# A change to a kernel

A Trainium2 kernel in Tile for eight cores. Each change is traced through the code before it is run; then its result is given, and at the end why.

## The inputs

From the reference program:

~~~python
kernel_name = 'mk_seq_postln_d1_jaxref_r4_4009cc'
~~~

The reference program's inputs, by name, type and shape, before any split over the cores:

~~~text
L0_attn_x: bfloat16 [2, 4096, 256]
L0_attn_sin: bfloat16 [1024, 16]
L0_attn_cos: bfloat16 [1024, 16]
L0_attn_decay: bfloat16 [16, 2, 1]
L0_attn_Wq: bfloat16 [256, 256]
L0_attn_Wv: bfloat16 [256, 256]
L0_attn_Wo: bfloat16 [256, 256]
L0_attn_Wg: bfloat16 [256, 256]
L0_attn_ln_g: bfloat16 [256]
L0_attn_ln_b: bfloat16 [256]
L0_ffn_gate_W: bfloat16 [256, 8]
L0_ffn_W1: bfloat16 [8, 256, 512]
L0_ffn_b1: bfloat16 [8, 512]
L0_ffn_W2: bfloat16 [8, 512, 256]
L0_ffn_b2: bfloat16 [8, 256]
~~~

## The kernel

This version passes the check below.

~~~python
import itertools
import numpy as np
import ml_dtypes
import concourse.bass as bass
import concourse.libnrt as libnrt
import concourse.replica_groups as rgroups
from concourse import mybir
F = mybir.dt.float32
B = mybir.dt.bfloat16
I32 = mybir.dt.int32
U32 = mybir.dt.uint32
ACT = mybir.ActivationFunctionType
ALU = mybir.AluOpType
AX = mybir.AxisListType
C = 56
CP = 64
CH = [2, 2, 2, 2]
EPS = 1e-5
_A = [("id", 128), ("hm", 32), ("bit", 7), ("one", 1), ("e8", 8)]
_B = [("dg", 128), ("off", 128), ("tri", 128), ("io", 64), ("id2", 128)]
def _offsets(spec):
    o, n = {}, 0
    for k, w in spec:
        o[k] = slice(n, n + w)
        n += w
    return o, n
def _tables():
    p = np.arange(128)
    v = {
        "id": np.eye(128),
        "hm": np.stack([(j * 8 + p // 16)[:, None] == np.arange(16)[None] for j in range(2)], 1).reshape(128, 32),
        "bit": np.stack([((127 - p) >> b) & 1 for b in range(7)], 1),
        "one": np.full((128, 1), 1.0 / 256),
        "e8": np.tile(np.arange(8), (128, 1)),
        "dg": np.eye(128) - 1.0 / 256,
        "off": np.full((128, 128), -1.0 / 256),
        "tri": p[:, None] < p[None, :],
        "io": np.tile(np.where(np.arange(64) < C, np.arange(64) + 1, 300), (128, 1)),
        "id2": 2 * np.eye(128),
    }
    return [np.concatenate([np.asarray(v[k], np.float32) for k, _ in s], 1).astype(ml_dtypes.bfloat16) for s in (_A, _B)]
def _carry_masks():
    m = np.zeros((8, 128, 3, 8), np.float32)
    for r in range(8):
        for k in range(3):
            s = r % 4 - 1 - k
            if s >= 0:
                m[r, :, k, (r // 4) * 4 + s] = 1.0
    return m.reshape(8, 128 * 24)
def _phys(arm, r):
    return libnrt.logical_to_physical_core_id(arm.logical - arm.logical % 8 + r, arm.node_id_4)
def _mask(arm, s, r):
    return rgroups.get_dma_mask_from_physical(_phys(arm, s), _phys(arm, r))
def input_shard_spec():
    return {"L0_attn_x": ("core_a", ("core_b", "hbm"), None)}
def kernel(tc, ins, outs):
    nc = tc.nc
    V, S, G, T = nc.vector, nc.scalar, nc.gpsimd, nc.tensor
    x = ins["L0_attn_x"]
    out = outs[0]
    pid = nc.gpsimd.partition_id()
    ta, tb = _tables()
    ca_d = nc.inline_tensor(ta)
    cb_d = nc.inline_tensor(tb)
    msk_d = nc.inline_tensor(_carry_masks())
    (oa, na), (ob_, nb_) = _offsets(_A), _offsets(_B)
    N8 = len(CH)
    with tc.sbuf_pool(name="sb", bufs=1) as sb, tc.sbuf_pool(name="wk", bufs=3) as wk, \
            tc.psum_pool(name="ps", bufs=2) as ps:
        eall = sb.tile([128, 8, 2], F, name="eall")
        every = sb.tile([128, 8, 8 * 256], B, name="every")
        xt = sb.tile([128, 8, 256], B, name="xt")
        csa = sb.tile([128, na], B, name="csa")
        csb = sb.tile([128, nb_], B, name="csb")
        K = {k: csa[:, s] for k, s in oa.items()}
        K.update({k: csb[:, s] for k, s in ob_.items()})
        dec = sb.tile([128, 32], B, name="dec")
        wr = {n: sb.tile([128, 2, 256], B, name="r" + n) for n in ("Wv", "Wq", "Wg", "Wo")}
        rows = sb.tile([36, 128], B, name="rows")
        gw = sb.tile([128, 2, 8], B, name="gw")
        b2r = sb.tile([64, 256], B, name="b2r")
        cmask = sb.tile([128, 3, 8], F, name="cmask")
        W1 = sb.tile([128, 8, 2, 512], B, name="W1")
        W2 = sb.tile([128, 8, 4, 256], B, name="W2")
        def wload(eng, n):
            eng.dma_start(wr[n][:], ins["L0_attn_" + n][:].rearrange("(k p) d -> p k d", p=128))
        nc.sync.dma_start(dec[:], ins["L0_attn_decay"][:].rearrange("h a b -> (h a b)").unsqueeze(0).to_broadcast([128, 32]))
        nc.scalar.dma_start(csa[:], ca_d[:])
        nc.sync.dma_start(xt[:, 0:4], x[0, 0:512, :].rearrange("(b p) d -> p b d", p=128))
        nc.scalar.dma_start(xt[:, 4:8], x[0, 512:1024, :].rearrange("(b p) d -> p b d", p=128))
        wload(nc.sync, "Wv")
        wload(nc.scalar, "Wq")
        wload(nc.sync, "Wg")
        nc.scalar.dma_start(csb[:], cb_d[:])
        wload(nc.sync, "Wo")
        nc.sync.dma_start(rows[0:32], ins["L0_ffn_b1"][:].rearrange("e (c p) -> (e c) p", p=128))
        nc.sync.dma_start(rows[32:34], ins["L0_attn_ln_g"][:].rearrange("(c p) -> c p", p=128))
        nc.sync.dma_start(rows[34:36], ins["L0_attn_ln_b"][:].rearrange("(c p) -> c p", p=128))
        nc.sync.dma_start(gw[:], ins["L0_ffn_gate_W"][:].rearrange("(k p) e -> p k e", p=128))
        ident = K["id"]
        E = mybir.EngineType
        sbt = lambda n, shp, dt=F: sb.tile(shp, dt, name=n)
        mh, warm, wz = sbt("mh", [128, 1]), sbt("warm", [128, 1]), sbt("wz", [128, 512], B)
        sq, fb, R, Q = sbt("sq", [128, 10, 16]), sbt("fb", [128, 7, 16]), sbt("R", [128, 4, 16]), sbt("Q", [128, 8, 16])
        Pb, zb = sbt("Pb", [128, 8, 16], B), sbt("zb", [128, 2, 16], B)
        lamc, lk, tmp16, eloc = sbt("lamc", [128, 2]), sbt("lk", [128, 2]), sbt("tmp16", [128, 2, 16]), sbt("eloc", [128, 2])
        tl, tk = sbt("tl", [128, 2, 16]), sbt("tk", [128, 2, 16])
        coef, cols, gb, nb1 = sbt("coef", [128, 2, 8]), sbt("cols", [128, 36]), sbt("gb", [128, 4]), sbt("nb1", [128, 32])
        WoG, WoB, Ig = (sbt(n, [128, 2, 264], B) for n in ("WoG", "WoB", "Ig"))
        ones, gsn, e8 = sbt("ones", [128, 128], B), sbt("gsn", [128, 8]), sbt("e8", [128, 8])
        xT = sbt("xT", [128, 2, 1024], B)
        wT = {n: sbt("t" + n, [128, 2, 256], B) for n in ("Wv", "Wq", "Wg")}
        most = sbt("most", [128, 1])
        mall = sbt("mall", [128, 8, 1])
        every2 = nc.dram_tensor("every2", [N8, 8, 128, 512], B)
        one1, cnt = sbt("one1", [128, 1], B), sbt("cnt", [1, 64])
        st = sbt("st", [128, 2, 1024])
        carry = sbt("carry", [128, 2])
        hTs = [sbt("hT%d" % i, [128, 4, 2, CP], B) for i in range(8)]
        hm = K["hm"].rearrange("p (j h) -> p j h", j=2)
        bits = K["bit"].unsqueeze(2).to_broadcast([128, 7, 16])
        lam0 = dec[:].rearrange("p (h a) -> p h a", a=2)[:, :, 1]
        def bank(tag, shp, dt=F):
            return ps.tile(shp, dt, name=tag, bufs=3 if tag == "fa" else 1 if tag == "po" else 2)
        def rsq(o, v, shp):
            V.tensor_scalar(o, v, EPS, None, ALU.add)
            G.tensor_tensor(o, o, mh[:].to_broadcast(shp), ALU.pow)
        def cp(eng, dst, src):
            if eng is S:
                S.copy(dst, src)
            else:
                eng.tensor_copy(dst, src)
        def transposes(dst, srcs, eng, tag):
            p = bank(tag, [128, 4, 128], B)
            for i, s_ in enumerate(srcs):
                T.transpose(p[:, i], s_, ident)
            cp(eng, dst, p[:, 0:len(srcs)])
        def wtrans(n, eng, tag):
            transposes(wT[n][:].rearrange("p k (c q) -> p k c q", q=128).rearrange("p k c q -> p (k c) q"),
                       [wr[n][:, c, k * 128:k * 128 + 128] for k in range(2) for c in range(2)], eng, tag)
        def transposes2(b0, eng, tag):
            p = bank(tag, [128, 2, 2, 128], B)
            for k in range(2):
                for b in range(2):
                    T.transpose(p[:, k, b], xt[:, b0 + b, k * 128:k * 128 + 128], ident)
            cp(eng, xT[:, :, b0 * 128:b0 * 128 + 256], p[:].rearrange("p k b q -> p k (b q)"))
        with tc.collective(replica_groups=[list(range(8))], shared_outs=[eall[:], every[:], mall[:], every2[:]], sems=8) as cc:
          with tc.manual_schedule(engines={E.PE, E.DVE, E.Activation, E.Pool, E.SP}):
            V.memset(wz[:], 0.0)
            G.memset(warm[:], 0.0)
            S.activation(warm[:], warm[:], ACT.Tanh)
            pw = bank("ph", [128, 512])
            for _ in range(8):
                T.matmul(pw[:], wz[:, 0:128], wz[:], start=True, stop=True)
            G.memset(b2r[:], 0.0)
            G.dma_start(cmask[:].rearrange("p a b -> p (a b)"), msk_d[bass.ds(pid, 1), :].rearrange("o (p c) -> (o p) c", p=128))
            for b in range(2):
                nc.sync.dma_start(b2r[b * 32:b * 32 + 8], ins["L0_ffn_b2"][:])
            G.memset(mh[:], -0.5)
            G.memset(ones[:], -1.0)
            G.memset(one1[:], 1.0)
            G.memset(most[:], 0.0)
            G.memset(Ig[:], 0.0)
            for h in hTs:
                G.memset(h[:, :, :, C:], 0.0)
            V.tensor_tensor(sq[:, 1], lam0, lam0, ALU.mult)
            V.tensor_copy(sq[:, 0], lam0)
            V.memset(Q[:, 7], 1.0)
            for b in range(1, 4):
                V.tensor_tensor(sq[:, b + 1], sq[:, b], sq[:, b], ALU.mult)
            V.scalar_tensor_tensor(fb[:, 0:4], sq[:, 0:4], 1.0, bits[:, 0:4], ALU.subtract, ALU.mult)
            V.tensor_tensor(sq[:, 5], sq[:, 4], sq[:, 4], ALU.mult)
            V.tensor_scalar(fb[:, 0:4], fb[:, 0:4], 1.0, None, ALU.add)
            V.tensor_tensor(sq[:, 6], sq[:, 5], sq[:, 5], ALU.mult)
            V.tensor_tensor(R[:, 0:2], fb[:, 0:2], fb[:, 2:4], ALU.mult)
            V.tensor_tensor(sq[:, 7], sq[:, 6], sq[:, 6], ALU.mult)
            V.scalar_tensor_tensor(fb[:, 4:7], sq[:, 4:7], 1.0, bits[:, 4:7], ALU.subtract, ALU.mult)
            V.tensor_tensor(sq[:, 8], sq[:, 7], sq[:, 7], ALU.mult)
            V.tensor_copy(Q[:, 6], sq[:, 7])
            V.tensor_scalar(fb[:, 4:7], fb[:, 4:7], 1.0, None, ALU.add)
            V.tensor_tensor(sq[:, 9], sq[:, 8], sq[:, 8], ALU.mult)
            V.tensor_tensor(Q[:, 4:6], Q[:, 6:8], sq[:, 8].unsqueeze(1).to_broadcast([128, 2, 16]), ALU.mult)
            V.tensor_tensor(R[:, 0:2], R[:, 0:2], fb[:, 4:6], ALU.mult)
            V.tensor_tensor(R[:, 2], R[:, 0], fb[:, 6], ALU.mult)
            V.tensor_tensor(Q[:, 0:4], Q[:, 4:8], sq[:, 9].unsqueeze(1).to_broadcast([128, 4, 16]), ALU.mult)
            V.tensor_tensor(R[:, 3], R[:, 1], R[:, 2], ALU.mult)
            V.tensor_tensor(tl[:], hm, sq[:, 0].unsqueeze(1).to_broadcast([128, 2, 16]), ALU.mult)
            V.tensor_tensor(Pb[:], Q[:], R[:, 3].unsqueeze(1).to_broadcast([128, 8, 16]), ALU.mult)
            transposes2(0, S, "py")
            wtrans("Wv", S, "ph")
            zp = bank("fa", [128, 2, 16])
            for k in range(2):
                for j in range(8):
                    T.matmul(zp[:, k], xt[:, j, k * 128:k * 128 + 128], Pb[:, j], start=j == 0, stop=j == 7)
            V.tensor_copy(zb[:], zp[:])
            wtrans("Wq", S, "py")
            ep = bank("fa", [128, 2, 16])
            for j in range(2):
                for k in range(2):
                    T.matmul(ep[:, j], wT["Wv"][:, k, j * 128:j * 128 + 128], zb[:, k], start=k == 0, stop=k == 1)
            V.tensor_tensor(tmp16[:], ep[:], hm, ALU.mult)
            V.tensor_reduce(eloc[:], tmp16[:], AX.X, ALU.add)
            inc = cc.remote_dma_broadcast_einops(eall[:], eloc[:], remote_sem=cc.sems[0], repeat="R p f -> S p R f")
            cc.wait_inc(cc.sems[0], inc, acquire=[eall[:]])
            wtrans("Wg", S, "ph")
            pc = bank("py", [128, 4, 128], B)
            T.transpose(pc[:, 0, 0:36], rows[:], ident[0:36, 0:36])
            po = bank("ph", [128, 4, 128], B)
            for k in range(2):
                for c in range(2):
                    T.transpose(po[:, k * 2 + c], wr["Wo"][:, c, k * 128:k * 128 + 128], ident)
            V.tensor_reduce(lamc[:], tl[:], AX.X, ALU.add)
            V.tensor_tensor(tk[:], hm, sq[:, 9].unsqueeze(1).to_broadcast([128, 2, 16]), ALU.mult)
            V.tensor_copy(cols[:], pc[:, 0, 0:36])
            V.tensor_reduce(lk[:], tk[:], AX.X, ALU.add)
            V.tensor_scalar(gb[:], cols[:, 32:36], 0.5, None, ALU.mult)
            V.tensor_tensor(lk[:], lk[:], lk[:], ALU.mult)
            for j in range(2):
                V.scalar_tensor_tensor(coef[:, j], cmask[:, 2], lk[:, j:j + 1], cmask[:, 1], ALU.mult, ALU.add)
            for j in range(2):
                V.scalar_tensor_tensor(coef[:, j], coef[:, j], lk[:, j:j + 1], cmask[:, 0], ALU.mult, ALU.add)
            pg = bank("py", [128, 2, 8])
            for k in range(2):
                for c in range(2):
                    T.matmul(pg[:, k], wr["Wo"][:, c, k * 128:k * 128 + 128], gw[:, c], start=c == 0, stop=c == 1)
            def fold(w, o):
                for k in range(2):
                    sc = gb[:, o + k:o + k + 1]
                    S.activation(w[:, k, 0:256], po[:, 2 * k:2 * k + 2].rearrange("p a b -> p (a b)"), ACT.Copy, scale=sc)
                    S.activation(w[:, k, 256:264], pg[:, k], ACT.Copy, scale=sc)
            for k in range(2):
                G.tensor_copy(Ig[:, k, k * 128:k * 128 + 128], ident)
                G.tensor_copy(Ig[:, k, 256:264], gw[:, k])
            G.tensor_scalar(nb1[:], cols[:, 0:32], -1.0, None, ALU.mult)
            G.tensor_copy(e8[:], K["e8"])
            for e, h in enumerate(hTs):
                G.tensor_copy(h[:, :, :, C], cols[:, e * 4:e * 4 + 4].unsqueeze(2).to_broadcast([128, 4, 2]))
            D = [dict() for _ in CH]
            first = [sum(CH[:i]) for i in range(N8)]
            def recv_carry():
                ct = sb.tile([128, 2, 8], F, name="ct")
                V.tensor_tensor(ct[:], eall[:].rearrange("p r j -> p j r"), coef[:], ALU.mult)
                V.tensor_reduce(carry[:], ct[:], AX.X, ALU.add)
                V.tensor_copy(W1[:, 0, 0, 0:2], eall[:, 0])
                for e in range(0, 8, 2):
                    for k in range(2):
                        nc.sync.dma_start(W1[:, e:e + 2, k], ins["L0_ffn_W1"][e:e + 2, k * 128:k * 128 + 128, :].rearrange("e p h -> p e h"))
                    nc.sync.dma_start(W2[:, e:e + 2], ins["L0_ffn_W2"][e:e + 2].rearrange("e (c p) d -> p e c d", p=128))
            def pre(ci):
                d = D[ci]
                NB, b0 = CH[ci], first[ci]
                n = NB * 128
                ts = slice(b0 * 128, b0 * 128 + n)
                tg = ("fa", "ph", "py", "fa")[ci]
                if ci:
                    transposes2(b0, S, tg)
                    yield
                pgt = bank(tg, [128, 2, n])
                for j in range(2):
                    for k in range(2):
                        T.matmul(pgt[:, j], wT["Wg"][:, k, j * 128:j * 128 + 128], xT[:, k, ts], start=k == 0, stop=k == 1)
                g2 = sb.tile([128, 2, n], B, name="g2_%d" % ci)
                th = wk.tile([128, 2, n], B, name="th", bufs=2)
                S.activation(th[:], pgt[:], ACT.Tanh, scale=0.5)
                d["g2"] = g2
                d["cx"] = cx = sb.tile([128, NB, 264], F, name="cx_%d" % ci)
                yield
                V.scalar_tensor_tensor(g2[:], th[:], 1.0, pgt[:], ALU.add, ALU.mult)
                yield
                for b in range(NB):
                    pb = bank(tg, [128, 264])
                    for j in range(2):
                        T.matmul(pb[:], xT[:, j, (b0 + b) * 128:(b0 + b) * 128 + 128], Ig[:, j], start=j == 0, stop=False)
                    for j in range(2):
                        T.matmul(pb[:], g2[:, j, b * 128:b * 128 + 128], WoB[:, j], start=False, stop=j == 1)
                    S.copy(cx[:, b], pb[:])
                    yield
            def front(ci):
                d = D[ci]
                NB, b0 = CH[ci], first[ci]
                n = NB * 128
                ts = slice(b0 * 128, b0 * 128 + n)
                g2, cx = d["g2"], d["cx"]
                def proj(w):
                    p = ps.tile([128, 2, n], F, name="fa", bufs=3)
                    for j in range(2):
                        for k in range(2):
                            T.matmul(p[:, j], wT[w][:, k, j * 128:j * 128 + 128], xT[:, k, ts], start=k == 0, stop=k == 1)
                    return p
                y = wk.tile([128, 2, n], B, name="y", bufs=2)
                z1 = wk.tile([128, 2, n], B, name="z1", bufs=2)
                sy = wk.tile([128, 2, n], B, name="sy", bufs=2)
                pv = proj("Wv")
                for j in range(2):
                    ini = carry[:, j:j + 1] if ci == 0 else st[:, j, b0 * 128 - 1:b0 * 128]
                    V.tensor_tensor_scan(st[:, j, ts], lamc[:, j:j + 1].to_broadcast([128, n]), pv[:, j], ini, ALU.mult, ALU.add)
                yield
                pq = proj("Wq")
                V.tensor_tensor(y[:], pq[:], st[:, :, ts], ALU.mult)
                yield
                pcn = ps.tile([128, 2, n], F, name="fa", bufs=3)
                for j in range(2):
                    for k in range(2):
                        T.matmul(pcn[:, j], K["dg"] if k == j else K["off"], y[:, k], start=k == 0, stop=k == 1)
                S.activation(sy[:], pcn[:], ACT.Square)
                V.tensor_tensor(z1[:], pcn[:], g2[:], ALU.mult)
                yield
                pst = ps.tile([128, NB], F, name="fa", bufs=3)
                for b in range(NB):
                    for j in range(2):
                        T.matmul(pst[:, b:b + 1], sy[:, j, b * 128:b * 128 + 128], K["one"], start=j == 0, stop=j == 1)
                ry = wk.tile([128, NB], F, name="ry")
                rsq(ry[:], pst[:], [128, NB])
                pas = []
                for b in range(NB):
                    pa = ps.tile([128, 264], F, name="fa", bufs=3)
                    for j in range(2):
                        T.matmul(pa[:], z1[:, j, b * 128:b * 128 + 128], WoG[:, j], start=j == 0, stop=j == 1)
                    pas.append(pa)
                yield
                r = wk.tile([128, NB, 264], F, name="r", bufs=2)
                mv = wk.tile([128, NB, 2], F, name="mv")
                lg = wk.tile([128, NB, 8], F, name="lg")
                bst = wk.tile([128, NB, V.BN_STATS_DIM], F, name="bst")
                for b in range(NB):
                    V.scalar_tensor_tensor(r[:, b], pas[b][:], ry[:, b:b + 1], cx[:, b], ALU.mult, ALU.add)
                for b in range(NB):
                    V.bn_stats(bst[:, b], r[:, b, 0:256])
                for b in range(NB):
                    V.bn_aggr(mv[:, b], bst[:, b])
                for b in range(NB):
                    V.scalar_tensor_tensor(lg[:, b], gsn[:], mv[:, b, 0:1], r[:, b, 256:264], ALU.mult, ALU.add)
                r1 = wk.tile([128, NB], F, name="r1")
                rsq(r1[:], mv[:, :, 1], [128, NB])
                m8 = wk.tile([128, NB, 8], F, name="m8")
                i8 = wk.tile([128, NB, 8], U32, name="i8")
                for b in range(NB):
                    V.max(m8[:, b], lg[:, b])
                for b in range(NB):
                    V.max_index(i8[:, b], m8[:, b], lg[:, b])
                ix = wk.tile([128, NB, 2], F, name="ix")
                V.tensor_copy(ix[:], i8[:, :, 0:2])
                M = wk.tile([128, NB, 2, 8], F, name="M")
                V.tensor_tensor(M[:], e8[:].unsqueeze(1).unsqueeze(1).to_broadcast([128, NB, 2, 8]),
                                ix[:].unsqueeze(3).to_broadcast([128, NB, 2, 8]), ALU.is_equal)
                mk = wk.tile([128, NB, 8], B, name="mk")
                V.tensor_tensor(mk[:], M[:, :, 0], M[:, :, 1], ALU.add)
                yield
                prk2 = ps.tile([128, 2, NB, 8], F, name="fa", bufs=3)
                prk = prk2[:, 0]
                T.matmul(prk.rearrange("p a b -> p (a b)"), K["tri"], mk[:].rearrange("p a b -> p (a b)"), start=True, stop=True)
                T.matmul(prk2[0:1, 1].rearrange("p a b -> p (a b)"), one1[:], mk[:].rearrange("p a b -> p (a b)"), start=True, stop=True)
                rkb = wk.tile([128, NB, 8], B, name="rkb")
                V.scalar_tensor_tensor(rkb[:], prk, 1.0, mk[:], ALU.add, ALU.mult)
                S.copy(cnt[:, b0 * 8:(b0 + NB) * 8], prk2[0:1, 1].rearrange("p a b -> p (a b)"))
                nm = wk.tile([128, NB], F, name="nm")
                V.scalar_tensor_tensor(nm[:], mv[:, :, 0], -1.0, r1[:], ALU.mult, ALU.mult)
                x1 = wk.tile([128, NB, 256], B, name="x1", bufs=4)
                for b in range(NB):
                    S.activation(x1[:, b], r[:, b, 0:256], ACT.Identity, bias=nm[:, b:b + 1], scale=r1[:, b:b + 1])
                io = K["io"].unsqueeze(1).to_broadcast([128, 8, CP])
                Sds = []
                for b in range(NB):
                    Sd = wk.tile([128, 8, CP], B, name="Sd")
                    V.tensor_tensor(Sd[:], io, rkb[:, b].unsqueeze(2).to_broadcast([128, 8, CP]), ALU.is_equal)
                    Sds.append(Sd)
                Sw = wk.tile([128, NB, 8, CP], B, name="Sw", bufs=4)
                XS = [wk.tile([128, 8, NB, C], B, name="XS%d" % k) for k in range(2)]
                ST = wk.tile([128, NB, 4, 128], B, name="ST", bufs=4)
                d.update(x1=x1, XS=XS, ST=ST)
                yield
                for b in range(NB):
                    Sd = Sds[b]
                    for k in range(2):
                        px = ps.tile([128, 8, C], F, name="fa", bufs=3)
                        T.matmul(px[:], x1[:, b, k * 128:k * 128 + 128], Sd[:, :, 0:C], start=True, stop=True)
                        cp(S if k else V, XS[k][:, :, b], px[:])
                    yield
                bc8 = lambda a: a.unsqueeze(2).to_broadcast([128, NB, 8])
                d8 = wk.tile([128, NB, 8], F, name="d8")
                V.tensor_tensor(d8[:], m8[:], m8[:, :, 0:1].to_broadcast([128, NB, 8]), ALU.subtract)
                V.tensor_tensor(d8[:], d8[:], bc8(r1[:]), ALU.mult)
                ex = wk.tile([128, NB, 8], F, name="ex")
                S.activation(ex[:], d8[:], ACT.Exp)
                Z = wk.tile([128, NB], F, name="Z")
                V.tensor_reduce(Z[:], ex[:], AX.X, ALU.add)
                den = wk.tile([128, NB], F, name="den")
                V.scalar_tensor_tensor(den[:], Z[:], 1e-8, ex[:, :, 0], ALU.mult, ALU.add)
                V.tensor_tensor(den[:], den[:], ex[:, :, 1], ALU.add)
                V.reciprocal(den[:], den[:])
                w12 = wk.tile([128, NB, 2], F, name="w12")
                V.tensor_tensor(w12[:], ex[:, :, 0:2], den[:].unsqueeze(2).to_broadcast([128, NB, 2]), ALU.mult)
                V.tensor_tensor(M[:], M[:], w12[:].unsqueeze(3).to_broadcast([128, NB, 2, 8]), ALU.mult)
                cw = wk.tile([128, NB, 8], F, name="cw")
                V.tensor_tensor(cw[:], M[:, :, 0], M[:, :, 1], ALU.add)
                for b in range(NB):
                    G.tensor_tensor(Sw[:, b], Sds[b][:], cw[:, b].unsqueeze(2).to_broadcast([128, 8, CP]), ALU.mult)
                G.tensor_copy(Sw[:, :, :, C], cw[:])
                cwb = wk.tile([128, NB, 32], B, name="cwb", bufs=4)
                G.memset(cwb[:], 0.0)
                G.tensor_copy(cwb[:, :, 0:8], cw[:])
                co = wk.tile([128, NB, 8], B, name="co", bufs=4)
                G.tensor_scalar(co[:], rkb[:], float(C), None, ALU.is_gt)
                G.tensor_tensor(co[:], co[:], cw[:], ALU.mult)
                d.update(Sw=Sw, cwb=cwb, co=co)
                yield
            def scatter(ci):
                d, NB = D[ci], CH[ci]
                ST, Sw, cwb = d["ST"], d["Sw"], d["cwb"]
                for b in range(NB):
                    transposes(ST[:, b], [Sw[:, b, 2 * q:2 * q + 2].rearrange("p a b -> p (a b)") for q in range(4)], S, "fa")
                    yield
                pct = ps.tile([32 * NB, 128], B, name="fa", bufs=3)
                T.transpose(pct[:], cwb[:].rearrange("p a b -> p (a b)"), ident)
                d["cwT"] = wk.tile([32 * NB, 128], B, name="cwT", bufs=4)
                S.copy(d["cwT"][:], pct[:])
                yield
            def first_layer(ci, e):
                d, NB = D[ci], CH[ci]
                if e == 0:
                    d["ye"] = wk.tile([128, 4, NB, 256], B, name="ye", bufs=4)
                w = NB * C
                ph = ps.tile([128, 4, w], F, name="ph")
                for c in range(4):
                    for k in range(2):
                        T.matmul(ph[:, c], W1[:, e, k, c * 128:c * 128 + 128], d["XS"][k][:, e].rearrange("p a b -> p (a b)"), start=k == 0, stop=k == 1)
                V.tensor_tensor(hTs[e][:, :, 0:NB, 0:C], ph[:].rearrange("p c (b s) -> p c b s", s=C),
                                nb1[:, e * 4:e * 4 + 4].unsqueeze(2).unsqueeze(3).to_broadcast([128, 4, NB, C]), ALU.max)
            def second_layer(ci, q, blocks, eng):
                d = D[ci]
                n = len(blocks)
                py = ps.tile([128, n, 256], F, name="py")
                for b in blocks:
                    for c in range(4):
                        for i in range(2):
                            T.matmul(py[i * 64:i * 64 + 64, b - blocks[0]], hTs[2 * q + i][:, c, b], W2[:, 2 * q + i, c], start=c == 0, stop=c == 3)
                cp(eng, d["ye"][:, q, blocks[0]:blocks[0] + n], py[:])
            def combine(ci, blocks, tag, dst=None):
                d = D[ci]
                n, g0 = len(blocks), first[ci] + blocks[0]
                last = n < CH[ci]
                if dst is not None:
                    ob = dst
                elif ci < 2:
                    ob = wk.tile([128, n, 256], B, name="ob")[:]
                    d["ob"] = ob
                else:
                    ob = every[:, 0, g0 * 256:(g0 + n) * 256].rearrange("p (b d) -> p b d", d=256)
                mv2 = wk.tile([128, n, 2], F, name="mv2")
                po2 = bank(tag, [128, n, 256])
                for k, b in enumerate(blocks):
                    T.matmul(po2[:, k], K["id2"], d["x1"][:, b], start=True, stop=False)
                    T.matmul(po2[:, k], d["cwT"][b * 32:b * 32 + 32], b2r[b * 32:b * 32 + 32], start=False, stop=False)
                    for q in range(4):
                        T.matmul(po2[:, k], d["ST"][:, b, q], d["ye"][:, q, b], start=False, stop=q == 3)
                    bst = wk.tile([128, V.BN_STATS_DIM], F, name="bst2")
                    V.bn_stats(bst[:], po2[:, k])
                    V.bn_aggr(mv2[:, k], bst[:])
                    yield
                r2 = wk.tile([128, n], F, name="r2")
                rsq(r2[:], mv2[:, :, 1], [128, n])
                yield
                if last:
                    V.tensor_scalar(ob[:, 0, :], po2[:, 0], mv2[:, 0, 0:1], r2[:, 0:1], ALU.subtract, ALU.mult)
                else:
                    nm2 = wk.tile([128, n], F, name="nm2")
                    V.scalar_tensor_tensor(nm2[:], mv2[:, :, 0], -1.0, r2[:], ALU.mult, ALU.mult)
                    for k in range(n):
                        S.activation(ob[:, k, :], po2[:, k], ACT.Identity, bias=nm2[:, k:k + 1], scale=r2[:, k:k + 1])
                yield
            def store(g0, n):
                for a_ in range(2):
                    dst = out[a_].rearrange("(r b p) d -> p r b d", r=4, p=128)
                    src = every[:, a_ * 4:a_ * 4 + 4].rearrange("p r (b d) -> p r b d", d=256)
                    for b in range(g0, g0 + n):
                        nc.sync.dma_start(dst[:, :, b], src[:, :, b])
            sems = iter(cc.sems[1:])
            def send(ci, blocks):
                d = D[ci]
                n, g0 = len(blocks), first[ci] + blocks[0]
                cs = slice(g0 * 256, (g0 + n) * 256)
                sem = next(sems)
                if ci < 2:
                    inc = cc.remote_dma_broadcast_einops(every[:, :, cs], d["ob"].rearrange("p a b -> p (a b)"), remote_sem=sem, repeat="R p f -> S p R f")
                    cc.wait_inc(sem, inc, acquire=[every[:, :, cs]])
                    store(g0, n)
                    return
                for arm in tc.SwitchCoreId([E.Pool, E.SP], n=128):
                    rk_ = arm.logical % 8
                    if rk_:
                        a = libnrt.CoreAddress.from_physical(_phys(arm, 0))
                        cc.remote_dma(every[:, rk_, cs], every[:, 0, cs], remote_sem=sem,
                                      pid=a.pnc, routing_id=a.rid, dma_engine_mask=_mask(arm, rk_, 0))
                    else:
                        cc.wait_entry_barrier(synchronizes=[])
                        tot = sum(bin(_mask(arm, s, 0)).count("1") for s in range(1, 8))
                        cc.wait_inc(sem, tot, acquire=[every[:, :, cs]])
                        store(g0, n)
            def tell():
                V.tensor_reduce(most[0:1], cnt[:], AX.X, ALU.max)
                sem = next(sems)
                inc = cc.remote_dma_broadcast_einops(mall[:], most[:], remote_sem=sem, repeat="R p f -> S p R f")
                cc.wait_inc(sem, inc, acquire=[mall[:]])
                full = sbt("full", [1, 1], I32)
                V.tensor_reduce(full[:], mall[0:1].rearrange("p r f -> p (r f)"), AX.X, ALU.max)
                return full
            def spill(cis):
                one = lambda nm, shp, dt=B: wk.tile(shp, dt, name=nm, bufs=1)
                xo, coT, row, ho, aT = (one(nm, [128, n_, 4, 128]) for nm, n_ in (("xo", 2), ("coT", 1), ("row", 1), ("ho", 4), ("aT", 2)))
                pair = [(D[ci], b) for ci in cis for b in range(CH[ci])]
                px = [bank("py", [128, 4, 128], B) for _ in range(2)]
                pc_ = bank("ph", [128, 4, 128], B)
                for n_, (d, b) in enumerate(pair):
                    for k in range(2):
                        T.transpose(px[k][:, n_], d["x1"][:, b, k * 128:k * 128 + 128], ident)
                    T.transpose(pc_[0:8, n_], d["co"][:, b], ident)
                for k in range(2):
                    V.tensor_copy(xo[:, k], px[k][:])
                V.tensor_copy(coT[0:8, 0], pc_[0:8])
                acc = [bank("fa", [128, 4, 128]) for _ in range(2)]
                for e in range(8):
                    pw_ = bank("fa", [128, 4, 128])
                    T.matmul(pw_[:], ident[0:8, e:e + 1].to_broadcast([8, 128]), coT[0:8, 0], start=True, stop=True)
                    V.tensor_copy(row[:, 0], pw_[:])
                    for c in range(4):
                        ph_ = bank("ph", [128, 4, 128])
                        for k in range(2):
                            T.matmul(ph_[:], W1[:, e, k, c * 128:c * 128 + 128], xo[:, k], start=k == 0, stop=k == 1)
                        V.scalar_tensor_tensor(ho[:, c], ph_[:], nb1[:, e * 4 + c:e * 4 + c + 1], row[:, 0], ALU.max, ALU.mult)
                    for c in range(4):
                        for k in range(2):
                            T.matmul(acc[k][:], W2[:, e, c, k * 128:k * 128 + 128], ho[:, c], start=e == 0 and c == 0, stop=e == 7 and c == 3)
                for k in range(2):
                    V.tensor_copy(aT[:, k], acc[k][:])
                for n_, (d, b) in enumerate(pair):
                    pb_ = bank("py", [128, 2, 128], B)
                    for k in range(2):
                        T.transpose(pb_[:, k], aT[:, k, n_], ident)
                    x1b = d["x1"][:, b]
                    V.scalar_tensor_tensor(x1b, pb_[:].rearrange("p a b -> p (a b)"), 0.5, x1b, ALU.mult, ALU.add)
            def step(g, n=1):
                for _ in range(n):
                    if next(g, g) is g:
                        return False
                return True
            def drain(g):
                while step(g):
                    pass
            pres = [pre(i) for i in range(N8)]
            fronts = [front(i) for i in range(N8)]
            step(pres[0])
            fold(WoB, 2)
            fold(WoG, 0)
            pe = bank("py", [128, 8])
            for k in range(2):
                T.matmul(pe[:], ones[:], gw[:, k], start=k == 0, stop=k == 1)
            V.tensor_copy(gsn[:], pe[:])
            recv_carry()
            step(fronts[0])
            step(fronts[0])
            step(pres[0])
            step(pres[1])
            step(pres[1])
            step(fronts[0])
            step(pres[0], 2)
            step(fronts[0])
            step(pres[1], 2)
            step(pres[2], 2)
            step(fronts[0])
            step(pres[1])
            step(fronts[0])
            step(fronts[0], 2)
            step(fronts[0])
          if True:
            drain(fronts[0])
            scat = [scatter(i) for i in range(N8)]
            both = [0, 1]
            todo = []
            lag = None
            fill = itertools.chain(pres[1], fronts[1], pres[2], scat[0], fronts[2], pres[3], scat[1], fronts[3], scat[2], scat[3])
            def work():
                if todo:
                    if isinstance(todo[0], tuple):
                        send(*todo.pop(0))
                    elif not step(todo[0]):
                        todo.pop(0)
                        work()
            for ci in range(N8):
                drain(pres[ci])
                drain(fronts[ci])
                for q in range(4):
                    for i in range(2):
                        first_layer(ci, 2 * q + i)
                        step(fill, 2)
                        if ci == N8 - 1:
                            work()
                    if lag:
                        second_layer(*lag, both if lag[0] < N8 - 1 else [0], S)
                        if lag[1] == 3:
                            drain(scat[lag[0]])
                            todo += [combine(lag[0], both, "po"), (lag[0], both)]
                    lag = (ci, q)
                    step(fill, 2)
                    work()
            for t in todo:
                send(*t) if isinstance(t, tuple) else drain(t)
            z = N8 - 1
            full = tell()
            second_layer(z, 3, [0], S)
            drain(scat[z])
            c0, c1 = combine(z, [0], "fa"), combine(z, [1], "fa")
            for q in range(4):
                second_layer(z, q, [1], V if q % 2 else S)
                step(c0)
            send(z, [0])
            drain(c1)
            send(z, [1])
            full = nc.values_load(full[:], min_val=0, max_val=128)
            with tc.If(full > C, preferred_fallthrough_block=True):
                spill([0, 1])
                spill([2, 3])
                sem, inc = next(sems), 0
                for ci in range(N8):
                    ob = wk.tile([128, 2, 256], B, name="ob")
                    drain(combine(ci, both, "po", ob[:]))
                    inc += cc.remote_dma_broadcast_einops(every2[ci], ob[:].rearrange("p a b -> p (a b)"), remote_sem=sem, repeat="R p f -> S R p f")
                cc.wait_inc(sem, inc, acquire=[every2[:]])
                for ci in range(N8):
                    for r_ in range(8):
                        t0 = (r_ % 4) * 1024 + ci * 256
                        nc.sync.dma_start(out[r_ // 4, t0:t0 + 256, :].rearrange("(b p) d -> p b d", p=128), every2[ci, r_].rearrange("p (b d) -> p b d", d=256))
~~~

## The check

Each version is built for the chip and then run in the instruction-level simulator with its race detector on. The run must end, and the outputs must be finite and agree with the reference within bounds. A version can fail by a data race, a semaphore race, a deadlock, NaN or inf, wrong values, a read of memory that it has not written, or a refusal by the build. The simulator fills memory that was never written with NaN and refuses most reads of bytes that still belong to an earlier tile. Tile gives a tile its slot at its first write; tiles of one tag take their slots in the order in which the code first writes them, while other ready work may be reordered; a deadlock over slots is found when the kernel is built.

## Change 1, to the kernel above

~~~diff
--- before.py
+++ after.py
@@ -121,7 +121,7 @@
         bits = K["bit"].unsqueeze(2).to_broadcast([128, 7, 16])
         lam0 = dec[:].rearrange("p (h a) -> p h a", a=2)[:, :, 1]
         def bank(tag, shp, dt=F):
-            return ps.tile(shp, dt, name=tag, bufs=3 if tag == "fa" else 1 if tag == "po" else 2)
+            return ps.tile(shp, dt, name=tag, bufs=1 if tag in ("po", "fb") else 2)
         def rsq(o, v, shp):
             V.tensor_scalar(o, v, EPS, None, ALU.add)
             G.tensor_tensor(o, o, mh[:].to_broadcast(shp), ALU.pow)
@@ -268,7 +268,7 @@
                 V.scalar_tensor_tensor(g2[:], th[:], 1.0, pgt[:], ALU.add, ALU.mult)
                 yield
                 for b in range(NB):
-                    pb = bank(tg, [128, 264])
+                    pb = bank("fa" if ci > 1 else tg, [128, 264])
                     for j in range(2):
                         T.matmul(pb[:], xT[:, j, (b0 + b) * 128:(b0 + b) * 128 + 128], Ig[:, j], start=j == 0, stop=False)
                     for j in range(2):
@@ -282,7 +282,7 @@
                 ts = slice(b0 * 128, b0 * 128 + n)
                 g2, cx = d["g2"], d["cx"]
                 def proj(w):
-                    p = ps.tile([128, 2, n], F, name="fa", bufs=3)
+                    p = ps.tile([128, 2, n], F, name="fa", bufs=2)
                     for j in range(2):
                         for k in range(2):
                             T.matmul(p[:, j], wT[w][:, k, j * 128:j * 128 + 128], xT[:, k, ts], start=k == 0, stop=k == 1)
@@ -298,14 +298,14 @@
                 pq = proj("Wq")
                 V.tensor_tensor(y[:], pq[:], st[:, :, ts], ALU.mult)
                 yield
-                pcn = ps.tile([128, 2, n], F, name="fa", bufs=3)
+                pcn = ps.tile([128, 2, n], F, name="fa", bufs=2)
                 for j in range(2):
                     for k in range(2):
                         T.matmul(pcn[:, j], K["dg"] if k == j else K["off"], y[:, k], start=k == 0, stop=k == 1)
                 S.activation(sy[:], pcn[:], ACT.Square)
                 V.tensor_tensor(z1[:], pcn[:], g2[:], ALU.mult)
                 yield
-                pst = ps.tile([128, NB], F, name="fa", bufs=3)
+                pst = ps.tile([128, NB], F, name="fa", bufs=2)
                 for b in range(NB):
                     for j in range(2):
                         T.matmul(pst[:, b:b + 1], sy[:, j, b * 128:b * 128 + 128], K["one"], start=j == 0, stop=j == 1)
@@ -313,12 +313,12 @@
                 rsq(ry[:], pst[:], [128, NB])
                 pas = []
                 for b in range(NB):
-                    pa = ps.tile([128, 264], F, name="fa", bufs=3)
+                    pa = ps.tile([128, 264], F, name="fa", bufs=2)
                     for j in range(2):
                         T.matmul(pa[:], z1[:, j, b * 128:b * 128 + 128], WoG[:, j], start=j == 0, stop=j == 1)
                     pas.append(pa)
                 yield
-                r = wk.tile([128, NB, 264], F, name="r", bufs=2)
+                r = wk.tile([128, NB, 264], F, name="r", bufs=3)
                 mv = wk.tile([128, NB, 2], F, name="mv")
                 lg = wk.tile([128, NB, 8], F, name="lg")
                 bst = wk.tile([128, NB, V.BN_STATS_DIM], F, name="bst")
@@ -332,6 +332,7 @@
                     V.scalar_tensor_tensor(lg[:, b], gsn[:], mv[:, b, 0:1], r[:, b, 256:264], ALU.mult, ALU.add)
                 r1 = wk.tile([128, NB], F, name="r1")
                 rsq(r1[:], mv[:, :, 1], [128, NB])
+                yield
                 m8 = wk.tile([128, NB, 8], F, name="m8")
                 i8 = wk.tile([128, NB, 8], U32, name="i8")
                 for b in range(NB):
@@ -346,7 +347,7 @@
                 mk = wk.tile([128, NB, 8], B, name="mk")
                 V.tensor_tensor(mk[:], M[:, :, 0], M[:, :, 1], ALU.add)
                 yield
-                prk2 = ps.tile([128, 2, NB, 8], F, name="fa", bufs=3)
+                prk2 = bank("fb", [128, 2, NB, 8])
                 prk = prk2[:, 0]
                 T.matmul(prk.rearrange("p a b -> p (a b)"), K["tri"], mk[:].rearrange("p a b -> p (a b)"), start=True, stop=True)
                 T.matmul(prk2[0:1, 1].rearrange("p a b -> p (a b)"), one1[:], mk[:].rearrange("p a b -> p (a b)"), start=True, stop=True)
@@ -372,7 +373,7 @@
                 for b in range(NB):
                     Sd = Sds[b]
                     for k in range(2):
-                        px = ps.tile([128, 8, C], F, name="fa", bufs=3)
+                        px = bank("fb" if ci else ("ph", "py", "fa", "fb")[2 * b + k], [128, 8, C])
                         T.matmul(px[:], x1[:, b, k * 128:k * 128 + 128], Sd[:, :, 0:C], start=True, stop=True)
                         cp(S if k else V, XS[k][:, :, b], px[:])
                     yield
@@ -408,9 +409,9 @@
                 d, NB = D[ci], CH[ci]
                 ST, Sw, cwb = d["ST"], d["Sw"], d["cwb"]
                 for b in range(NB):
-                    transposes(ST[:, b], [Sw[:, b, 2 * q:2 * q + 2].rearrange("p a b -> p (a b)") for q in range(4)], S, "fa")
+                    transposes(ST[:, b], [Sw[:, b, 2 * q:2 * q + 2].rearrange("p a b -> p (a b)") for q in range(4)], S, "fb")
                     yield
-                pct = ps.tile([32 * NB, 128], B, name="fa", bufs=3)
+                pct = bank("fb", [32 * NB, 128], B)
                 T.transpose(pct[:], cwb[:].rearrange("p a b -> p (a b)"), ident)
                 d["cwT"] = wk.tile([32 * NB, 128], B, name="cwT", bufs=4)
                 S.copy(d["cwT"][:], pct[:])
@@ -567,6 +568,7 @@
             step(pres[1], 2)
             step(pres[2], 2)
             step(fronts[0])
+            step(fronts[0])
             step(pres[1])
             step(fronts[0])
             step(fronts[0], 2)
@@ -577,7 +579,18 @@
             both = [0, 1]
             todo = []
             lag = None
-            fill = itertools.chain(pres[1], fronts[1], pres[2], scat[0], fronts[2], pres[3], scat[1], fronts[3], scat[2], scat[3])
+            def mix(*gs):
+                gs = list(gs)
+                while gs:
+                    for g in list(gs):
+                        if not step(g):
+                            gs.remove(g)
+                        else:
+                            yield
+            def early(i):
+                return itertools.islice(fronts[i], 5)
+            fill = itertools.chain(pres[1], early(1), mix(itertools.chain(fronts[1], scat[0]), itertools.chain(pres[2], early(2), pres[3])),
+                                   mix(itertools.chain(fronts[2], scat[1]), early(3)), fronts[3], scat[2], scat[3])
             def work():
                 if todo:
                     if isinstance(todo[0], tuple):
~~~

### Trace

1. The hunks in order.
 - `bank`: tag `fa` goes from 3 to 2 buffers, and new tag `fb` gets 1.
 - `pre`: `pb` moves to `fa` for ci 2 and 3.
 - `proj`, `pcn`, `pst`, `pa`: `bufs=2`.
 - `r`: 2 to 3 buffers.
 - `front`: a new `yield` after `r1`.
 - `prk2`: to `fb`.
 - `px`: to `fb` for ci > 0; for ci 0, to `ph`, `py`, `fa`, `fb` in turn.
 - `scatter`: `transposes` and `pct` go to `fb`.
 - Manual part: one extra `step(fronts[0])`.
 - `fill`: `mix` and `early` interleave the generators.
 - No hunk touches `spill`, `combine`, `first_layer` or `second_layer`.

2. PSUM total. Before: `fa` 3, `ph` 2, `py` 2, `po` 1, which is 8 banks. After: `fa` 2, `ph` 2, `py` 2, `po` 1, `fb` 1, again 8. The Trainium skill's PSUM page gives 8 banks of 2 KiB per partition, so it fits exactly. Each tile stays within a bank: `px` is 8*56*4 = 1792 bytes, `pgt` 2*256*4 = 2048, `pa` 264*4 = 1056.

3. SBUF. `r` grows by 2*264*4 = 2112 bytes per partition. The large tiles (`every` 32768, `W1` and `W2` 16384 each, `ye` 16384, `XS` 10752, the `spill` set 10240 and the rest) come to roughly 200,000 bytes against about 212,992 usable. No refusal is visible here.

4. The extra yield in `front`. Yields now fall after: scan (1), `y` (2), `z1` (3), `pas` (4), `r1` (5), `mk` (6), `Sds` and `d.update` (7), two `px` steps (8, 9), tail (10). `early(i)` takes 5 items, so it ends after `r1`. Is `d["g2"]` set before `front(i)` starts? `fill` runs `pres[1]` before `early(1)`, and `pres[2]` before `early(2)`; `pres[3]` ends inside the first `mix`, before `early(3)` in the second. Closed by the chain order.

5. Scan state. `front(2)` reads `st[:, j, b0*128-1:b0*128]`, written by the first step of `front(1)`. `early(1)` is complete before the first `mix` opens, and `early(2)` before the second. The carried column therefore has its writer ahead of its reader.

6. `scat[0]` needs `d["Sw"]`, set at the end of `front(0)`; `drain(fronts[0])` precedes the loop. `scat[1]` stands in the second `mix`, after the first `mix` has exhausted `fronts[1]`. `mix` removes a finished generator, and stepping a drained one returns False. No KeyError is found.

7. Manual part, `fa` with 2 slots. `fronts[0]` step 4 leaves two `pa` tiles in `fa` after `pst` has been read by `rsq`. Until they are read, `pres[1]` works in `ph` and `pres[2]` in `py`. The next `step(fronts[0])` reads both in `scalar_tensor_tensor(r[:, b], pas[b][:], ...)`. The operand `cx[:, b]` for both blocks exists, because `pres[0]` has had its four steps by then. No cycle there.

8. Could `pb` on `fa` for ci 2 and 3 block against two outstanding `pas` of another chunk? Those `pas` wait only on VectorE reads whose operands (`ry`, an already made `cx`) do not need the new `pb`. Outside the manual part ready work may be reordered, so the reads run and free the slots. This place shows no cycle.

9. `fb` with one slot: `prk2` is read by `rkb` and by `S.copy(cnt...)`; each `px` is read by one `cp`; each transpose tile by one copy. Each holder is released by a reader that does not need the next `fb` tile.

10. Later users of `fa`: the tail and `spill`. In the tail, `c0` and `c1` hold one `po2` each, at most two, and every other `fa` user has been drained by then. That fits.

11. `spill` holds `acc = [bank("fa", [128, 4, 128]) for _ in range(2)]` and, inside `for e in range(8)`, takes `pw_ = bank("fa", [128, 4, 128])`. Both go through `bank`, which now gives `fa` two slots. Are three tiles live together? By hand:
 - e = 0: the first `fa` write is `T.matmul(pw_[:], ...)`, taking slot 0. `V.tensor_copy(row[:, 0], pw_[:])` reads it, and slot 0 is then free. `ho` is formed, and the matmuls with `start=e == 0 and c == 0` first write `acc[0]` and `acc[1]`, taking both slots.
 - e = 1: the new `pw_` matmul needs an `fa` slot. Slots 0 and 1 hold `acc[0]` and `acc[1]`.
 - Release of `acc[k]` needs its last accessor, `V.tensor_copy(aT[:, k], acc[k][:])`, which follows the matmuls up to `stop=e == 7 and c == 3`.
 - Those for e = 1 read `ho`, made by `scalar_tensor_tensor(ho[:, c], ph_[:], ..., row[:, 0], ALU.max, ALU.mult)`; `row` for e = 1 comes from the `pw_` that cannot get a slot.
 So `pw_` waits for `acc`, and `acc` waits for `pw_`.

12. Can reordering escape this? Tiles of one tag are first written in code order: `pw_`(0), `acc[0]`, `acc[1]`, `pw_`(1). The second `pw_` cannot pass ahead of the accumulators. With three slots, the earlier version had 2 + 1 = 3 and just fitted. No printed hunk moves `pw_` to another tag.

13. Does `tc.If(full > C, ...)` hide it? The branch is decided at run time, but both `spill` calls are traced and scheduled in the build whatever `full` turns out to be. The slot wait is found there, even for inputs that never overflow 56 slots.

14. Ranking. The `spill` cycle is certain on every schedule and is met at build time, before any run. The generator reordering and the new `fb` tag show no fault. The forecast is a deadlock over `fa` slots, found when the kernel is built.

Verdict before the run: it deadlocks (chance of passing: 3 in 100).

### Result

The version deadlocked.

~~~text
concourse.bass_interp.DeadlockException: Deadlock detected!
Tile fa_2384 (needed by I-2385, InstMatmult from kernel.py::524) is waiting for a slot of tag 'fa' (without tag= or offset=, a tile's tag is its name) of pool 'ps' (bufs=2); all of that tag's slots are held by fa_2355, fa_2356.
Tile ph_2395 (needed by I-2396, InstMatmult from kernel.py::529) is waiting for a slot of tag 'ph' (without tag= or offset=, a tile's tag is its name) of pool 'ps' (bufs=2); all of that tag's slots are held by ph_2387, ph_2391.
If the tiles on a line above must be live at the same time, raise bufs= for their tag or give some of them another tag.
Core 0, ins I-2386, InstTensorCopy from kernel.py::525 deadlocked waiting for instruction I-2385, InstMatmult from kernel.py::524 to complete in instruction I-2386
Core 0, ins I-2390, InstTensorScalarPtr from kernel.py::530 deadlocked waiting for instruction I-2386, InstTensorCopy from kernel.py::525 to complete in instruction I-2390
Core 0, ins I-2394, InstTensorScalarPtr from kernel.py::530 deadlocked waiting for instruction I-2386, InstTensorCopy from kernel.py::525 to complete in instruction I-2394
Core 0, ins I-2397, InstMatmult from kernel.py::529 deadlocked waiting for instruction I-2396, InstMatmult from kernel.py::529 to start in instruction I-2397
Core 0, ins I-2398, InstTensorScalarPtr from kernel.py::530 deadlocked waiting for instruction I-2397, InstMatmult from kernel.py::529 to complete in instruction I-2398
Core 0, ins I-2400, InstMatmult from kernel.py::529 deadlocked waiting for instruction I-2396, InstMatmult from kernel.py::529 to start in instruction I-2400
Core 0, ins I-2402, InstTensorScalarPtr from kernel.py::530 deadlocke
~~~

## Trying a fix

Step 11 found this: `fa_2384` fits `pw_` for e = 1, and `fa_2355`, `fa_2356` the two `acc` tiles. `ph_2395` is a consequence. The printed message is cut. The repair can supply a third bank; idle `fb` does so within 8 banks.

~~~diff
--- before.py
+++ after.py
@@ -521,5 +521,5 @@
                 acc = [bank("fa", [128, 4, 128]) for _ in range(2)]
                 for e in range(8):
-                    pw_ = bank("fa", [128, 4, 128])
+                    pw_ = bank("fb", [128, 4, 128])
                     T.matmul(pw_[:], ident[0:8, e:e + 1].to_broadcast([8, 128]), coT[0:8, 0], start=True, stop=True)
                     V.tensor_copy(row[:, 0], pw_[:])
~~~

`acc` keeps both `fa` slots, while each `pw_` takes the single `fb` slot and frees it at the copy into `row`, which waits for no later `fb` tile. The tile is 2048 bytes, one bank, so the total stays at 8. All fronts and scatters are written before `spill`, so `fb` is free. The remaining risk is a second fault in the reordered generators that the deadlock hid; steps 4 to 10 give no sign of one. Chance of passing: 88 in 100.

The patched version passed the check.

The pass confirms that `pw_` on `fb` removes the slot cycle; no second fault appeared behind it in the check, and the patched version was not run on a chip. The patch cures the fault and undoes no line of the change. It gives up no overlap against the starting kernel: there too the accumulators left `pw_` one slot of three, so from the second trip on its matmul waited for the previous trip's copy into `row`. The change's reordering and its other `fb` moves were not tested one by one.

## Why change 1 failed

The deciding rule is in the message: tiles that must be live at the same time need more slots in their tag, or some of them need another tag. Before the change `bufs=3` protected these lines of `spill`: two slots for the accumulators held across the loop and one for the `pw_` of each trip. The two `ph` tiles that the message names as holders are read together with `row`, which this trip's `pw_` has not yet filled.

On a chip. The build stops while the instructions are being ordered, so no program exists and nothing reaches a chip.

The trace in hindsight. The forecast was right. Step 11 decided it by running e = 0 and e = 1 by hand, where the first trip alone looks free. Steps 12 and 13 hold as well: the cycle was met while instructions were being ordered.

Step 1 is wrong in one detail: `pb` moves to `fa` only for ci 2, because for ci 3 `tg` was already "fa". This does not touch the verdict. Step 3's "roughly 200,000 bytes" is an estimate with no full sum. The patched version passes with only the PSUM tag of `pw_` altered, which settles the space doubt and, for the check, the reordering and `fb` doubts of steps 4 to 10.

To carry over. When a change lowers `bufs` for a shared PSUM tag, recount every user of that tag, unedited helpers and `tc.If` bodies included: tiles held across a loop plus those that must be live at the same time within one trip must fit, and the second trip needs tracing as well as the first.
